# A change to a kernel

A Trainium2 kernel in raw Bass. Each change is traced through the code before it is run; then its result is given, and at the end why.

## The kernel

This version passes the check below. Parts that the changes do not touch are left out, as marked.

~~~python
from contextlib import ExitStack
import numpy as np
import concourse.bass as bass
from concourse import mybir
F32 = mybir.dt.float32
F32R = mybir.dt.float32r
I32 = mybir.dt.int32
U32 = mybir.dt.uint32
ALU = mybir.AluOpType
ACT = mybir.ActivationFunctionType
AX = mybir.AxisListType
P = 128
EPS = 1e-5
def at_least(eng, sem, value):
    if isinstance(value, int) and value <= 0:
        return
    eng.wait_ge(sem, value)
def apart(eng):
    eng.nop(nofuse=True)
def build(nc, x, Wqk_t, Wv_t, Wo_t, tau_t, Wqk_c, Wv_c, Wo_c, tau_c, ln1_w, ln1_b, ln2_w, ln2_b,
          gamma1, gamma2, router_W, router_b, W1, b1, W2, b2, out):
    NB, S, D = x.shape
    H = tau_t.shape[0]
    CH = tau_c.shape[0]
    DH = D // H
    CD = D // CH
    NE, _, F = W1.shape
    KC = D // P
    FC = F // P
    TOK = NB * S
    TILES = TOK // P
    TB = S // P
    GT = 4
    GROUPS = TILES // GT
    GN = GT * P
    GB = GROUPS // NB
    HC = P // DH
    SLOT_TILES = (TOK - NE) // P + NE
    VW = DH + 1
    NCHUNK = S // 512
    QK_SCALE = 1.0 / float(np.sqrt(DH))
    CQ_SCALE = 1.0 / float(np.sqrt(S))
    xt = x.rearrange("b (t p) d -> p (b t) d", p=P)
    outt = out.rearrange("b (t p) d -> p (b t) d", p=P)
    q_parts = nc.dram_tensor("q_parts", [2, NB * D, S], F32).ap()
    w_parts = nc.dram_tensor("w_parts", [2, NB * H, S], F32).ap()
    x_slots = nc.dram_tensor("x_slots", [SLOT_TILES * P, D], F32).ap()
    y_slots = nc.dram_tensor("y_slots", [SLOT_TILES * P, D], F32).ap()
    xn_rows = nc.dram_tensor("xn_rows", [P, TILES, D], F32).ap()
    a_turned = nc.dram_tensor("a_turned", [NB * D, S], F32).ap()
    b1_cols = nc.dram_tensor("b1_cols", [NE, P, FC], F32).ap()
    with ExitStack() as ctx:
        def sb(name, shape, dt=F32):
            return ctx.enter_context(nc.sbuf_tensor(name, shape, dt))
        def sem(name):
            return ctx.enter_context(nc.semaphore(name))
        ps = ctx.enter_context(nc.psum_tensor("ps", [P, 8, 512], F32))
        XNW = sb("XNW", [P, 3 * 2 * KC * F])
# ... lines 59 to 71 stand in the diff
        wvcT = sb("wvcT", [P, KC, D])
        l1w = sb("l1w", [P, KC])
        l1b = sb("l1b", [P, KC])
        l2w = sb("l2w", [P, D])
        l2b = sb("l2b", [P, D])
        g1r = sb("g1r", [P, D])
        g2r = sb("g2r", [P, D])
        tau_e = sb("tau_e", [P, NB * H])
        tauc = sb("tauc", [P, KC])
        tau_x = sb("tau_x", [1, NB * H * TB // 4])
        ones = sb("ones", [P, P])
        blockones = sb("blockones", [P, P])
        diag = sb("diag", [P, CD])
        gate = sb("gate", [P, TILES])
        pos_u = sb("pos_u", [P, TILES], U32)
        emap = sb("emap", [1, SLOT_TILES], I32)
        nhalf = sb("nhalf", [P, 2, GT])
        mv1 = sb("mv1", [P, 2, GT, 2])
        st1 = sb("st1", [P, 2, GT, 6])
        vv = sb("vv", [P, 2, 2, GT])
        ve1 = vv[:, :, 0]
        rs1 = sb("rs1", [P, 2, GT])
        rs_all = sb("rs_all", [P, 2, TILES])
        nmr = sb("nmr", [P, 2, GT])
        bq = sb("bq", [P, KC])
        bv = sb("bv", [P, D])
        bv_heads = bv[:, :].rearrange("p (h d) -> p h d", h=H)
        xg = sb("xg", [P, 2, GT, D])
        mid = ctx.enter_context(ExitStack())
        stat = mid.enter_context(nc.sbuf_tensor("stat", [P, 2, S], F32R))
        mov = mid.enter_context(nc.sbuf_tensor("mov", [P, 2, S // 2], F32R))
# ... lines 103 to 105 left out
            def take(shape, dt=F32):
                n = int(np.prod(shape))
                words = n if dt == F32 else n // 2
                v = area[:, at[0]:at[0] + words]
                at[0] += words
                assert at[0] <= area.shape[1], at[0]
                if dt != F32:
                    v = v.bitcast(dt)
                if len(shape) > 1:
                    names = "abcdef"[:len(shape)]
                    v = v.rearrange("p (" + " ".join(names) + ") -> p " + " ".join(names),
                                    **{k: s for k, s in zip(names, shape)})
                return v
            return take
        DEEP = 4
        probs = views(shared[:, :])([DEEP, S])
        take = views(shared[:, :])
        xng = take([2, GT, D])
        zg = take([2, GT, D])
        zT = take([2, KC, GN])
        l1bw = take([KC, P])
        rinv = take([TILES])
        qp = views(XN_REST)([2, 2, KC, GN])
        take = views(XN_REST[:, 2 * KC * GN:])
        wqk_raw = take([KC, D])
# ... lines 131 to 137 stand in the diff
        b2s = take([3, D])
        take = views(work[:, :])
        Vh = take([2, TB, VW])
        lent = take([2 * 2 * GN])
        wp = views(lent)([2, 2, GN])
        take_b = views(lent)
        o_rows = take_b([512])
        o_cols = take_b([512])
        hT = take_b([FC, P])
        rec = take([TB])
        big = take([2 * S])
        take_b = views(big)
        qf = take_b([KC, GN])
        sq = take_b([KC, GN])
        qr = take_b([KC, GN])
        wf = take_b([GN])
        wr = take_b([GN])
        spare = take([3 * GN])
        take_b = views(spare)
        lg = take_b([TILES, NE])
        ex = take_b([TILES, NE])
        mask = take_b([TILES, NE])
        cnt = take_b([TILES, NE])
        cum = take_b([TILES, NE])
# ... lines 162 to 168 stand in the diff
        s8i = take([NE]).bitcast(I32)
        io_i = take([SLOT_TILES]).bitcast(I32)
        io_k = take([SLOT_TILES])
        ek = take([SLOT_TILES, NE])
        ek1 = take([SLOT_TILES])
        io_e = take([NE])
        io_ei = take([NE]).bitcast(I32)
        b1row = take([P])
        b1T = take([NE * FC])
        xload = [sem("x_loaded0"), sem("x_loaded1")]
        const_loaded = sem("const_loaded")
        weights_loaded = sem("weights_loaded")
        late_loaded = sem("late_loaded")
        turned_loaded = sem("turned_loaded")
        pool_step = sem("pool_step")
        stats1_step = sem("stats1_step")
        shift_spread = sem("shift_spread")
        shifts_ready = sem("shifts_ready")
        shifts_taken = sem("shifts_taken")
        weights_scaled = sem("weights_scaled")
        neg_mean_ready = sem("neg_mean_ready")
        rinv_step = sem("rinv_step")
        w_rest_ready = sem("w_rest_ready")
        w_upper_ready = sem("w_upper_ready")
        rest_ready = sem("rest_ready")
        q2_ready = sem("q2_ready")
        dve_route_step = sem("dve_route_step")
        consts_made = sem("consts_made")
        zero_made = sem("zero_made")
        slots_zeroed = sem("slots_zeroed")
        var1_ready = sem("var1_ready")
        rstd1_ready = sem("rstd1_ready")
        xn_ready = sem("xn_ready")
        z_ready = sem("z_ready")
# ... lines 203 to 209 stand in the diff
        q_taken = sem("q_taken")
        q_split = sem("q_split")
        v_ready = sem("v_ready")
        v_taken = sem("v_taken")
        w_ready = sem("w_ready")
        w_taken = sem("w_taken")
        w_split = sem("w_split")
        q_stored = [sem("q_stored0"), sem("q_stored1")]
        w_stored = [sem("w_stored0"), sem("w_stored1")]
        b1_turned = sem("b1_turned")
        b1_copied = sem("b1_copied")
        b1_stored = sem("b1_stored")
        lg_ready = sem("lg_ready")
        routed = sem("routed")
        logits_shifted = sem("logits_shifted")
        logits_exp = sem("logits_exp")
        mask_ready = sem("mask_ready")
        ranks_ready = sem("ranks_ready")
        iota_rows = sem("iota_rows")
        rows_set = sem("rows_set")
# ... lines 230 to 240 left out
        def fill_stack(sp, i, hh):
            r0 = i * 2 * DH + hh * DH
            w = w_parts[:, bass.ds(i * 2 + hh, 1), :].rearrange("c h n -> (c h) n")
            for r in range(2):
                at = r * HALF
                for k, part in enumerate((0, 0, 1)):
                    sp.dma_start(stat_raw[at + k * DH:at + (k + 1) * DH, hh], q_parts[part, bass.ds(r0, DH), :]
                                 ).then_inc(stack_loaded[hh], 16)
                for k, part in enumerate((0, 1, 0)):
                    sp.dma_start(mov_raw[at + k * DH:at + (k + 1) * DH, hh].rearrange("d (k n) -> d k n", k=2),
                                 q_parts[part, bass.ds(r0, DH), :].rearrange("d (k r n) -> d r k n", r=2, k=2)[:, r]
# ... lines 252 to 255 left out
        def keep(G, par):
            nc.sync.wait_ge(xn_ready, G + 1)
            nc.sync.dma_start(XN[:, bass.ds(G * GT, GT), :], xng[:, par]).then_inc(xn_kept[par], 16)
            nc.sync.dma_start(xn_rows[:, bass.ds(G * GT, GT), :], xng[:, par]).then_inc(xn_kept[par], 16)
        def store_q(G, par):
            b, tok = G // GB, (G % GB) * GN
            nc.sync.wait_ge(q_split, G + 1)
            for part in range(2):
                nc.sync.dma_start(q_parts[part, bass.ds(b * D, D), bass.ds(tok, GN)]
                     .rearrange("(c p) n -> p c n", p=P), qp[:, par, part]).then_inc(q_stored[par], 16)
        def store_w(G, par):
            b, tok = G // GB, (G % GB) * GN
            nc.sync.wait_ge(w_split, G + 1)
            for c in range(KC):
                nc.sync.dma_start(w_parts[:, bass.ds(b * H + c * HC, HC), bass.ds(tok, GN)].rearrange("c h n -> h c n"),
                     wp[32 * c:32 * c + HC, par]).then_inc(w_stored[par], 16)
        def split_q(G, par):
            nc.vector.wait_ge(q_taken, 2 * G + 2)
            at_least(nc.vector, q_stored[par], 2 * 16 * (G // 2))
            nc.vector.scalar_tensor_tensor(qr, qf, SPLIT, qf, ALU.mult, ALU.subtract).then_inc(rest_ready, 1)
            nc.vector.wait_ge(rest_ready, G + 1)
            nc.vector.scalar_tensor_tensor(qp[:, par, 0], qf, SPLIT, qr, ALU.mult, ALU.subtract
                                   ).then_inc(q2_ready, 1)
            nc.vector.wait_ge(q2_ready, G + 1)
            nc.vector.tensor_tensor(qp[:, par, 1], qf, qp[:, par, 0], ALU.subtract).then_inc(q_split, 1)
        def split_w(G, par):
            rows = slice(0, 64)
            w = wp[rows, par]
            nc.vector.wait_ge(w_taken, G + 1)
            at_least(nc.vector, w_stored[par], 2 * 16 * (G // 2))
            nc.vector.scalar_tensor_tensor(wr[rows], wf[rows], SPLIT, wf[rows], ALU.mult, ALU.subtract
                                   ).then_inc(w_rest_ready, 1)
            nc.vector.wait_ge(w_rest_ready, G + 1)
            nc.vector.scalar_tensor_tensor(w[:, 0], wf[rows], SPLIT, wr[rows], ALU.mult, ALU.subtract
                                   ).then_inc(w_upper_ready, 1)
            nc.vector.wait_ge(w_upper_ready, G + 1)
            nc.vector.tensor_tensor(w[:, 1], wf[rows], w[:, 0], ALU.subtract).then_inc(w_split, 1)
        def fill_v(i, hh):
            head = 2 * i + hh
            nc.gpsimd.tensor_tensor(Vh[:, hh, :, 0:DH], V[:, bass.ds(head // H, 1), :, bass.ds(head % H, 1)]
# ... lines 296 to 301 stand in the diff
        with nc.Block() as block:
            @block.sync
            def _(sp):
                def load_x(G, par):
                    at_least(sp, xn_ready, G - 1)
                    at_least(sp, z_ready, G - 1)
                    sp.dma_start(xg[:, par], xt[:, bass.ds(G * GT, GT), :]).then_inc(xload[par], 16)
                load_x(0, 0)
                load_x(1, 1)
                def weight(dst, src):
                    sp.dma_start(dst, src).then_inc(weights_loaded, 16)
                def const(dst, src):
                    sp.dma_start(dst, src).then_inc(const_loaded, 16)
                weight(wqk_raw, Wqk_t.rearrange("(c p) n -> p c n", p=P))
                for c in range(KC):
                    weight(l1w[:, c:c + 1], ln1_w[c * P:(c + 1) * P].rearrange("(p a) -> p a", a=1))
                weight(wv_raw, Wv_t.rearrange("(c p) n -> p c n", p=P))
                for c in range(KC):
                    const(l1b[:, c:c + 1], ln1_b[c * P:(c + 1) * P].rearrange("(p a) -> p a", a=1))
                const(rw, router_W.rearrange("(c p) e -> p c e", p=P))
                const(rb, router_b.partition_broadcast(P))
                for b in range(NB):
                    const(tau_e[:, b * H:(b + 1) * H], tau_t.rearrange("h a b -> (h a b)").partition_broadcast(P))
# ... lines 325 to 330 left out
                sp.dma_start(b1row[0:NE * FC], b1.rearrange("e (c p) -> (e c) p", p=P)).then_inc(turned_loaded, 16)
# ... lines 332 to 337 left out
                for at in (AUX, HALF + AUX):
                    sp.dma_start(stat_raw[at:at + 2].rearrange("p a (k n) -> p (a k) n", n=P),
                                 ones[0:2, :].unsqueeze(1).broadcast_to([2, 2 * S // P, P])).then_inc(rows_set, 16)
                    sp.dma_start(mov_raw[at + 2:at + 4].rearrange("p a (k n) -> p (a k) n", n=P),
                                 ones[0:2, :].unsqueeze(1).broadcast_to([2, S // P, P])).then_inc(rows_set, 16)
                with sp.Fori(1, GB // 2) as it:
                    for par in range(2):
                        middle(2 * it + par, par)
                middle(GB, 0)
                keep(GB + 1, 1)
                load_x(GB + 3, 1)
                store_w(GB - 1, 1)
                sp.wait_ge(q_stored[0], 2 * 16 * GB // 2)
                sp.wait_ge(q_stored[1], 2 * 16 * GB // 2)
                for par in range(2):
                    sp.wait_ge(w_stored[par], 2 * 16 * GB // 2)
                sp.wait_ge(rows_set, 16 * 4)
                fill_stack(sp, 0, 0)
                store_q(GB, 0)
# ... lines 357 to 361 left out
            def _(pool):
# ... lines 363 to 367 left out
                nc.gpsimd.memset(sel[:, 0:HC], -0.5)
                nc.gpsimd.memset(sel[:, HC:], 0.0)
# ... lines 370 to 377 left out
                nc.gpsimd.affine_select(out=sel[:, 0:HC], in_=sel[:, 0:HC], compare_op=ALU.is_ge, fill=0.0,
# ... lines 379 to 381 left out
                                        compare_op=ALU.is_ge, fill=0.0, base=0, pattern=[[-CD, P // CD], [0, CD]],
                                        channel_multiplier=1).then_inc(pool_step, 1)
                pool.wait_ge(pool_step, 2)
                nc.gpsimd.affine_select(out=sel[:, 0:HC], in_=sel[:, 0:HC], compare_op=ALU.is_ge, fill=0.0,
                                        base=DH - 1, pattern=[[DH, HC]], channel_multiplier=-1)
                nc.gpsimd.affine_select(out=blockones[:, :].rearrange("p (a b) -> p a b", b=CD),
                                        in_=blockones[:, :].rearrange("p (a b) -> p a b", b=CD),
                                        compare_op=ALU.is_ge, fill=0.0, base=CD - 1, pattern=[[CD, P // CD], [0, CD]],
                                        channel_multiplier=-1)
                nc.gpsimd.tensor_copy(io_k[0:1], io_i[0:1]).then_inc(consts_made, 1)
                nc.gpsimd.iota(io_ei, pattern=[[1, NE]], base=0, channel_multiplier=0).then_inc(pool_step, 1)
                pool.wait_ge(pool_step, 3)
                nc.gpsimd.tensor_copy(io_e, io_ei).then_inc(iota_rows, 1)
                def rstd(G, par):
                    pool.wait_ge(var1_ready, G + 1)
                    nc.gpsimd.tensor_tensor(rs_all[:, :, bass.ds(G * GT, GT)], vv[:, par], nhalf[:, :, :], ALU.pow
                                            ).then_inc(rstd1_ready, 1)
                rstd(0, 0)
                rstd(1, 1)
                with pool.Fori(1, GROUPS // 2) as it:
# ... lines 402 to 408 stand in the diff
            def _(dve):
                def stats_x(G, par):
                    def step(n):
                        dve.wait_ge(stats1_step, G * 2 + n)
                        apart(dve)
                    dve.wait_ge(xload[par], 16 * (G // 2) + 16)
                    apart(dve)
                    for t in range(GT):
                        last = nc.vector.bn_stats(st1[:, par, t], xg[:, par, t])
                    last.then_inc(stats1_step, 1)
                    step(1)
                    for t in range(GT):
                        last = nc.vector.bn_aggr(mv1[:, par, t], st1[:, par, t])
                    last.then_inc(stats1_step, 1)
                    step(2)
                    nc.vector.tensor_scalar(vv[:, par, 0], mv1[:, par, :, 1], EPS, None, ALU.add)
                    nc.vector.tensor_scalar(vv[:, par, 1], mv1[:, par, :, 1], 1.0 + EPS, EPS * EPS,
                                            ALU.mult, ALU.add).then_inc(var1_ready, 1)
                def make_z(G, par):
                    dve.wait_ge(rstd1_ready, G + 1)
                    at_least(dve, xn_ready, G - 1)
                    nc.vector.scalar_tensor_tensor(nmr[:, par], mv1[:, par, :, 0], -1.0,
                                                   rs_all[:, 0, bass.ds(G * GT, GT)], ALU.mult, ALU.mult
                                                   ).then_inc(neg_mean_ready, 1)
                    at_least(dve, tr_ready, 2 * (G - 1))
                    for t in range(GT):
                        last = nc.vector.tensor_scalar(zg[:, par, t], xg[:, par, t], mv1[:, par, t, 0:1],
                                                       rs_all[:, 1, bass.ds(G * GT + t, 1)], ALU.subtract, ALU.mult)
# ... lines 437 to 440 left out
                        stats_x(G + 1, 1 - par)
                    if not first:
                        split_q(G - 1, 1 - par)
                    if not isinstance(G, int) or G >= 2:
                        split_w(G - 2, par)
                stats_x(0, 0)
                group(0, 0, first=True)
                dve.wait_ge(const_loaded, 16 * N_CONST)
                nc.vector.tensor_scalar(tau_e[:, :], tau_e[:, :], 2.0 * QK_SCALE, None, ALU.mult).then_inc(scales_made, 1)
                dve.wait_ge(scales_made, 1)
                nc.vector.tensor_copy(tau_x[:, :].rearrange("p (h k) -> p h k", k=TB // 4),
                                      tau_e[0:1, :].unsqueeze(2).broadcast_to([1, NB * H, TB // 4])).then_inc(tau_spread, 1)
                group(1, 1)
                with dve.Fori(1, GROUPS // 2 - 1) as it:
                    for par in range(2):
                        group(2 * it + par, par)
                group(GROUPS - 2, 0)
                group(GROUPS - 1, 1, last=True)
                nc.vector.reciprocal(rinv, rs_all[:, 1]).then_inc(rinv_step, 1)
# ... lines 460 to 467 stand in the diff
                                        ).then_inc(lg_ready, 1)
                split_w(GROUPS - 2, 0)
            @block.scalar
            def _(act):
                def make_xn(G, par):
                    act.wait_ge(neg_mean_ready, G + 1)
                    at_least(act, xn_kept[par], 32 * (G // 2))
                    for t in range(GT):
                        last = nc.scalar.activation(xng[:, par, t], xg[:, par, t], ACT.Identity,
                                                    bias=nmr[:, par, t:t + 1],
                                                    scale=rs_all[:, 0, bass.ds(G * GT + t, 1)])
                    last.then_inc(xn_ready, 1)
# ... lines 480 to 486 stand in the diff
                        act.wait_ge(q_ready, 2 * G + M + 1)
                        if M == 0:
                            at_least(act, q_split, G)
                            at_least(act, w_ready, G)
# ... lines 491 to 505 stand in the diff
                def finish(G, par, last=False):
                    if not last:
# ... lines 508 to 515 stand in the diff
                    nc.scalar.activation(wqk[:, c], wqk_raw[:, c], ACT.Identity, scale=l1w[:, c:c + 1])
                    last = nc.scalar.activation(wv[:, c], wv_raw[:, c], ACT.Identity, scale=l1w[:, c:c + 1])
                last.then_inc(weights_scaled, 1)
                act.wait_ge(consts_made, 1)
                act.wait_ge(const_loaded, 16 * N_CONST)
                for c in range(KC):
                    last = nc.scalar.activation(l1bw[:, c], ones[:, :], ACT.Identity, scale=l1b[:, c:c + 1])
                last.then_inc(shift_spread, 1)
                for k in range(KC):
                    take_turned(0, 0, k)
                act.wait_ge(shifts_ready, 1)
                nc.scalar.copy(bq[:, :], ps[:, 7, 0:KC]).then_inc(shifts_taken, 1)
                make_xn(0, 0)
                act.wait_ge(shifts_taken, 1)
                take_q(0, 0)
                act.wait_ge(shifts_ready, 2)
                nc.scalar.copy(bv[:, :], ps[:, 7, D:2 * D]).then_inc(shifts_taken, 1)
                finish(0, 0)
                group(1, 1)
                with act.Fori(1, GROUPS // 2 - 1) as it:
# ... lines 536 to 540 left out
            def _(pe):
                def turn(G, par, k):
                    if k == 0:
                        pe.wait_ge(z_ready, G + 1)
                    at_least(pe, tr_taken, 2 * (G - 1) + k + 1)
                    for t in range(GT):
                        last = nc.tensor.transpose(ps[:, k, t * P:(t + 1) * P],
                                                   zg[:, par, t, k * P:(k + 1) * P], ident[:, :])
                    last.then_inc(tr_ready, 1)
                def shift_q():
                    pe.wait_ge(weights_loaded, 16 * N_WEIGHTS)
                    pe.wait_ge(const_loaded, 16 * N_CONST)
                    for M in range(KC):
                        for c in range(KC):
                            last = nc.tensor.matmul(ps[:, 7, M:M + 1], wqk_raw[:, c, M * P:(M + 1) * P], l1b[:, c:c + 1],
                                                    start=(c == 0), stop=(c == KC - 1))
                    last.then_inc(shifts_ready, 1)
                def shift_v():
                    pe.wait_ge(shift_spread, 1)
                    pe.wait_ge(shifts_taken, 1)
                    for c in range(KC):
# ... lines 562 to 596 stand in the diff
                    product_q(G, par)
                    if first:
                        shift_v()
# ... lines 600 to 608 stand in the diff
                    turn(0, 0, k)
                shift_q()
                pe.wait_ge(weights_scaled, 1)
                group(0, 0, first=True)
                group(1, 1)
                with pe.Fori(1, GROUPS // 2 - 1) as it:
                    for par in range(2):
                        group(2 * it + par, par)
                group(GROUPS - 2, 0)
                group(GROUPS - 1, 1, last=True)
        take_w = views(XNW[:, :])
        w1s = take_w([3, KC, F])
        w2s = take_w([3, FC, D])
        b1s = take([3, FC])
        take_s = views(spare)
        xsT = take_s([3, KC, P])
        ysb = take_s([3, D])
        HEADS = NB * H
        LAST = HEADS * TB
        START = 48
        TILES_AT = 2 * TB + 2
# ... lines 630 to 711 left out
        def turn_o(head):
            at_least(nc.vector, o_ready, head)
            nc.vector.wait_ge(av_done, TB * (head + 1))
            nc.vector.transpose(o_rows, ps[:, AV]).then_inc(o_turned, 1)
        def norm_o(head):
# ... lines 717 to 720 left out
            nc.vector.tensor_tensor(o[:, :, 0:DH], o[:, :, 0:DH], rec.unsqueeze(2).broadcast_to([P, TB, DH]),
                                    ALU.mult).then_inc(o_scaled, 1)
            nc.vector.wait_ge(o_scaled, head + 1)
            at_least(nc.vector, o_stored, 16 * NCHUNK * head)
            nc.vector.transpose(o_cols, o_rows).then_inc(o_ready, 1)
        with nc.Block() as block:
            @block.sync
            def _(sp):
                def load_stack(head):
                    at_least(sp, logits_ready, 2 * TB * (head - 1))
                    fill_stack(sp, head // 2, head % 2)
                def load_tile(n):
                    tt = n % SLOTS
                    at_least(sp, y_taken, n - SLOTS + 1)
                    e = sp.value_load(emap[0:1, n:n + 1], min_val=0, max_val=NE - 1)
# ... lines 736 to 738 left out
                    get(w1s[:, tt], W1[bass.ds(e, 1)].rearrange("e (c p) f -> p (e c) f", p=P))
                    get(b1s[:, tt], b1_cols[bass.ds(e, 1)].rearrange("e p c -> (e p) c"))
                    get(w2s[:, tt], W2[bass.ds(e, 1)].rearrange("e (c p) n -> p (e c) n", p=P))
                    get(b2s[:, tt], b2[bass.ds(e, 1), :].broadcast_to([P, D]))
# ... lines 743 to 750 left out
                sp.dma_start(b1_cols.rearrange("e p c -> p e c"),
                             b1T.rearrange("p (e c) -> p e c", e=NE)).then_inc(b1_stored, 16)
# ... lines 753 to 767 left out
                for g in range(LAST):
                    if g == TB * (head - 1) and head < HEADS:
                        load_stack(head)
                        head += 1
                    if g == TILES_AT:
                        sp.wait_ge(routed, 1)
                        sp.wait_ge(b1_stored, 16)
                        sp.wait_ge(scattered, 16 * TILES)
# ... lines 776 to 780 left out
                sp.wait_ge(o_stored, 16 * NCHUNK * H)
                sp.wait_ge(v_copied, H)
                sp.dma_start(AT[:, 0], a_turned[0:D].rearrange("(c p) n -> p c n", p=P)).then_inc(at_loaded[0], 16)
# ... lines 784 to 786 left out
            def _(pool):
                def copy_v(head):
                    at_least(pool, av_done, TB * (head - 1))
# ... lines 790 to 795 left out
                for t in range(TILES):
                    if t == TILES // 2:
                        copy_v(2)
                        store_o(0)
                    nc.gpsimd.indirect_dma_start(x_slots, bass.IndirectOffsetOnAxis(ap=pos_u[:, t:t + 1], axis=0),
# ... lines 801 to 804 left out
                for g in range(2 * TB, LAST):
                    if g % TB == 0:
                        head = g // TB - 1
# ... lines 808 to 815 left out
            def _(act):
# ... lines 817 to 821 left out
                def four(q, route=False):
                    act.reg_load(head_scale, tau_bits[0:1, bass.ds(q, 1)])
                    for k in range(DEEP):
                        g = DEEP * q + k
                        if route and k == 2:
                            act.wait_ge(logits_shifted, 1)
                            nc.scalar.activation(ex, lg, ACT.Exp).then_inc(logits_exp, 1)
                        if route and k == 3:
                            act.wait_ge(b1_turned, 1)
                            nc.scalar.copy(wvcT[:, :, :], ps[:, RING + 1].rearrange("p (a b) -> p a b", a=KC))
                            nc.scalar.copy(b1T, ps[:, RING, 0:NE * FC]).then_inc(b1_copied, 1)
                        for half in range(2):
                            act.wait_ge(logits_ready, 2 * g + half + 1)
                            if half == 0:
                                at_least(act, av_done, g - DEEP + 1)
# ... lines 837 to 844 left out
            def _(dve):
                nc.vector.memset(ps[:, AV], 0.0).then_inc(o_cleared, 1)
                def take_unit(u, use):
# ... lines 848 to 859 left out
                    elif kind == "y" and u[2] == FC - 1:
                        dve.wait_ge(y_ready, n + 1)
                        at_least(dve, y_stored[n % SLOTS], 16 * (n // SLOTS))
# ... lines 863 to 869 left out
                def over_experts(v):
                    return v.unsqueeze(2).broadcast_to([P, TILES, NE])
                def over_tiles(v):
                    return v.unsqueeze(1).broadcast_to([P, TILES, NE])
                mx, sm, pm, idx = (s32[:, k] for k in range(4))
                dve.wait_ge(lg_ready, 1)
                mark(nc.vector.tensor_reduce(mx, lg, AX.X, ALU.max))
                nc.vector.tensor_tensor(lg, lg, over_experts(mx), ALU.subtract).then_inc(logits_shifted, 1)
# ... lines 878 to 884 left out
                mark(nc.vector.tensor_tensor(lg, ex, over_experts(gate[:, :]), ALU.is_equal))
                dve.wait_ge(consts_made, 1)
                dve.wait_ge(iota_rows, 1)
                mark(nc.vector.tensor_scalar(s8[:, 0], io_e, float(NE), None, ALU.add))
                mark(nc.vector.scalar_tensor_tensor(lg, lg, -float(NE), over_tiles(s8[:, 0]), ALU.mult, ALU.add))
                mark(nc.vector.tensor_reduce(idx, lg, AX.X, ALU.min))
                nc.vector.tensor_tensor(mask, over_tiles(io_e), over_experts(idx), ALU.is_equal).then_inc(mask_ready, 1)
                dve.wait_ge(ranks_ready, 1)
                mark(nc.vector.tensor_copy(cnt, ps[:, Y, TILES * NE:2 * TILES * NE].rearrange("p (t e) -> p t e", e=NE)))
                for e in range(NE):
                    last = nc.vector.tensor_tensor_scan(cum[:, :, e], ones[:, 0:TILES], cnt[:, :, e], 0.0,
                                                        ALU.mult, ALU.add)
                mark(last)
                mark(nc.vector.tensor_scalar(s8[:, 1], cum[:, TILES - 1], float(P - 1), None, ALU.add))
# ... lines 899 to 901 left out
                mark(nc.vector.tensor_tensor_scan(s8[:, 3], ones[:, 0:NE], s8[:, 2], 0.0, ALU.mult, ALU.add))
# ... lines 903 to 906 left out
                mark(nc.vector.tensor_tensor(cum, ps[:, Y, 0:TILES * NE].rearrange("p (t e) -> p t e", e=NE), cum, ALU.add))
                mark(nc.vector.tensor_tensor(cum, cum, mask, ALU.mult))
                mark(nc.vector.tensor_reduce(mx, cum, AX.X, ALU.add))
                ends = s8[0:1, 3].unsqueeze(1).broadcast_to([1, SLOT_TILES, NE])
                mark(nc.vector.tensor_tensor(ek[0:1], io_k[0:1].unsqueeze(2).broadcast_to([1, SLOT_TILES, NE]), ends,
                                             ALU.is_ge))
                mark(nc.vector.tensor_reduce(ek1[0:1], ek[0:1], AX.X, ALU.add))
                mark(nc.vector.tensor_scalar(ek1[0:1], ek1[0:1], float(NE - 1), None, ALU.min))
# ... lines 915 to 922 left out
                for g in range(LAST):
                    if g % TB == 0 and g > 0:
                        turn_o(g // TB - 1)
                    for u in plan[g]:
                        take_unit(u, use)
                    if g % TB == 0 and g > 0:
                        norm_o(g // TB - 1)
            @block.tensor
            def _(pe):
                def logits(g):
                    hh, m = g // TB % 2, g % TB
                    if m == 0:
                        pe.wait_ge(stack_loaded[hh], 16 * STACK_DMAS * (g // (2 * TB) + 1))
                    for half in range(2):
                        at_least(pe, probs_ready, 2 * g + half - 1)
# ... lines 938 to 943 left out
                def values(g):
                    hh, m = g // TB % 2, g % TB
                    if m == 0:
                        pe.wait_ge(v_copied, g // TB + 1)
                        at_least(pe, o_turned, g // TB)
                    pe.wait_ge(probs_ready, 2 * g + 2)
                    for j in range(NCHUNK):
                        last = nc.tensor.matmul(ps[32 * j:32 * j + VW, AV], Vh[:, hh, m],
                                                probs[:, g % DEEP, j * 512:(j + 1) * 512],
                                                start=(m == 0), stop=(m == TB - 1), tile_position=(0, 32 * j))
                    last.then_inc(av_done, 1)
                def expert(u, use):
                    kind, n = u[0], u[1]
                    slot = n % SLOTS
                    if kind == "y":
                        f = u[2]
                        pe.wait_ge(ring_taken, use[("h", n, f)] + 1)
                        if f == 0:
                            at_least(pe, y_taken, n)
# ... lines 963 to 968 left out
                    if kind == "x":
                        c, k = u[2], use[("x", n)]
                        if c == 0:
                            at_least(pe, ring_taken, k - 1)
# ... lines 973 to 977 left out
                    else:
                        f, c = u[2], u[3]
                        k = use[("h", n, f)]
                        if c == 0:
                            at_least(pe, ring_taken, k - 1)
# ... lines 983 to 990 left out
                def weights_turned():
                    pe.wait_ge(turned_loaded, 16 * 2)
                    nc.tensor.transpose(ps[:, RING, 0:NE * FC], b1row[0:NE * FC], ident[0:NE * FC, 0:NE * FC])
# ... lines 994 to 998 left out
                def ranks():
                    pe.wait_ge(b1_copied, 1)
                    pe.wait_ge(mask_ready, 1)
                    picks, n = mask.rearrange("p t e -> p (t e)"), TILES * NE
# ... lines 1003 to 1019 left out
        late = sb("late", [P, 15616])
        take = views(late[:, :])
        a2T = [take([TOK])]
        a2g = take([2, GT, D])
        pblk = take([NB, KC, P])
        dd = take([NB, KC, CD])
        dm = take([NB, KC, CD])
        ll = take([NB, KC, CD])
        c4 = take([NB, 3, KC])
# ... lines 1029 to 1032 left out
        gram = take_m([NB, KC, D])
        t1 = take_m([NB, KC, D])
        rr = take_m([NB, KC, D])
        mb = take_m([NB, KC, D])
# ... lines 1037 to 1074 left out
        with nc.Block() as block:
            @block.sync
            def _(sp):
                def load(G, par):
                    sp.wait_ge(x_added, G - 1)
                    sp.dma_start(xg[:, par], xt[:, bass.ds(G * GT, GT), :]).then_inc(x_again[par], 16)
                def store(G):
                    sp.wait_ge(fin_taken, 2 * G + 2)
                    sp.dma_start(outt[:, bass.ds(G * GT, GT), :], XN[:, bass.ds(G * GT, GT)]).then_inc(out_stored, 16)
                load_xn(2)
                sp.wait_ge(o_stored, 16 * NCHUNK * NB * H)
                sp.wait_ge(v_copied, NB * H)
                for j in range(NCHUNK):
                    at = slice(j * 512, (j + 1) * 512)
                    sp.dma_start(AT[:, 1, :, at], a_turned[D:2 * D, at].rearrange("(c p) n -> p c n", p=P)
# ... lines 1090 to 1097 left out
            def _(pool):
# ... lines 1099 to 1108 left out
                for G in range(GROUPS):
# ... lines 1110 to 1115 left out
                    for t in range(G * GT, (G + 1) * GT):
                        nc.gpsimd.indirect_dma_start(YG[:, t], None, y_slots,
                                                     bass.IndirectOffsetOnAxis(ap=pos_u[:, t:t + 1], axis=0)
# ... lines 1119 to 1122 left out
            def _(act):
                def take_a2(G, par):
                    for c in range(KC):
                        act.wait_ge(ring3_ready, use_a2(G) + c + 1)
                        nc.scalar.copy(a2T[c][:, G * GN:(G + 1) * GN], ps[:, c]).then_inc(ring3_taken, 1)
                def take_gram(b):
                    act.wait_ge(gram_done, GB * (b + 1))
                    bank = ps[:, 4 + b].rearrange("p (c n) -> p c n", c=KC)
                    nc.scalar.copy(gram[:, b], bank).then_inc(gram_copied, 1)
                    act.wait_ge(corner_turned, b + 1)
                    nc.scalar.copy(gram[:, b, 1, 0:P], bank[:, 1, 0:P]).then_inc(gram_copied, 1)
                def take_t(b):
                    act.wait_ge(t_ready, b + 1)
                    nc.scalar.copy(t1[:, b].rearrange("p c n -> p (c n)"), ps[:, T_BANK[b]]).then_inc(t_copied, 1)
# ... lines 1137 to 1139 left out
                def take_r(b):
                    act.wait_ge(r_ready, b + 1)
                    nc.scalar.copy(rr[:, b].rearrange("p c n -> p (c n)"), ps[:, R_BANK[b]]).then_inc(r_copied, 1)
                def stage_f(G, par):
                    at_least(act, fin_ready, 2 * (G - 1))
                    nc.scalar.copy(a2s[:, par, 0], a2T[0][:, bass.ds(G * GN, GN)])
                    nc.scalar.copy(a2s[:, par, 1], a2T[1][:, bass.ds(G * GN, GN)]).then_inc(staged, 1)
                for G in range(GB):
# ... lines 1148 to 1166 left out
                with act.Fori(GB // 2, GROUPS // 2) as it:
# ... lines 1168 to 1170 left out
            def _(dve):
                turn_o(HEADS - 1)
                dve.wait_ge(o_turned, NB * H)
                nc.vector.memset(ps[:, 4:6], 0.0).then_inc(gram_cleared, 1)
                norm_o(HEADS - 1)
                def tile(v, G, t):
                    return v[:, bass.ds(G * GT + t, 1)].rearrange("p a d -> p (a d)")
                def add_expert(G, par):
                    dve.wait_ge(x_added, G + 1)
                    for t in range(GT):
                        last = nc.vector.scalar_tensor_tensor(tile(XN, G, t), tile(YG, G, t),
                                                              gate[:, bass.ds(G * GT + t, 1)], tile(XN, G, t),
# ... lines 1183 to 1185 left out
                def make_x1(G, par):
# ... lines 1187 to 1189 left out
                    for k in range(2):
                        dve.wait_ge(wo_ready, 2 * G + k + 1)
                        xv = XN[:, bass.ds(G * GT + 2 * k, 2)]
# ... lines 1193 to 1204 left out
                def make_a2(G, par):
                    at_least(dve, gram_done, G - 1)
# ... lines 1207 to 1261 left out
                def final(G, par):
                    add_expert(G, par)
                    for k in range(2):
                        dve.wait_ge(fin_ready, 2 * G + k + 1)
                        xv = XN[:, bass.ds(G * GT + 2 * k, 2)]
# ... lines 1267 to 1270 left out
                for G in range(GB + 1):
# ... lines 1272 to 1283 left out
                dve.wait_ge(gathered, 16 * TILES)
# ... lines 1285 to 1292 left out
                with dve.Fori(GB // 2, GROUPS // 2) as it:
# ... lines 1294 to 1296 left out
            def _(pe):
                def project(G, par):
                    b, at = G // GB, (G % GB) * GN
                    pe.wait_ge(at_loaded[b], 16 if b == 0 else 16 * NCHUNK)
                    for k in range(2):
                        at_least(pe, x1_ready, 2 * (G - 1) + k + 1)
                        for t in range(2):
                            cols = slice(at + (2 * k + t) * P, at + (2 * k + t + 1) * P)
                            for c in range(KC):
                                last = nc.tensor.matmul(ps[:, 2 + k, t * D:(t + 1) * D], AT[:, b, c, cols], wo[:, c],
                                                        start=(c == 0), stop=(c == KC - 1))
                        last.then_inc(wo_ready, 1)
                def turn_a2(G, par):
                    pe.wait_ge(a2_ready, G + 1)
                    for c in range(KC):
                        at_least(pe, ring3_taken, use_a2(G) + c - 1)
# ... lines 1313 to 1316 left out
                def gram_of(G, par):
                    pe.wait_ge(a2_ready, G + 1)
                    bank = ps[:, 4 + G // GB]
# ... lines 1320 to 1328 left out
                def product_t(b):
                    pe.wait_ge(gram_copied, 2 * b + 2)
                    for M in range(KC):
                        for c in range(KC):
                            last = nc.tensor.matmul(ps[:, T_BANK[b], M * D:(M + 1) * D], gram[:, b, c, M * P:(M + 1) * P],
                                                    wqkc[:, c], start=(c == 0), stop=(c == KC - 1))
                    last.then_inc(t_ready, 1)
                def product_dots(b):
                    pe.wait_ge(t_copied, b + 1)
                    at_least(pe, alg_shifted, b)
                    for M in range(KC):
                        for c in range(KC):
                            last = nc.tensor.matmul(ps[:, D_BANK[b], M * P:(M + 1) * P],
                                                    wqkc[:, c, M * P:(M + 1) * P], t1[:, b, c, M * P:(M + 1) * P],
# ... lines 1343 to 1348 left out
                def product_r(b):
                    pe.wait_ge(p_ready, b + 1)
                    at_least(pe, r_copied, b)
# ... lines 1352 to 1362 left out
                def finals(G, par):
                    b = G // GB
                    pe.wait_ge(staged, G + 1)
                    for k in range(2):
                        at_least(pe, fin_taken, 2 * (G - 2) + k + 1)
                        for t in range(2):
                            for c in range(KC):
                                last = nc.tensor.matmul(ps[:, FIN[par] + k, t * D:(t + 1) * D],
                                                        a2s[:, par, c, (2 * k + t) * P:(2 * k + t + 1) * P],
                                                        mb[:, bass.ds(b, 1), c].rearrange("p a n -> p (a n)"),
# ... lines 1373 to 1381 left out
                for G in range(GB):
# ... lines 1383 to 1411 left out
                with pe.Fori(GB // 2, GROUPS // 2) as it:
# ... lines 1413 to 1435 left out
~~~

## The check

Each version is built for the chip and then run in the instruction-level simulator with its race detector on. The run must end, and the outputs must be finite and agree with the reference within bounds. A version can fail by a data race, a semaphore race, a deadlock, NaN or inf, wrong values, a read of memory that it has not written, or a refusal by the build. The simulator fills memory that was never written with NaN and refuses most reads of bytes that still belong to an earlier tile. The race detector takes semaphore waits and drains, with what follows from them, as order. Queue order serves between TensorE's matmuls and transposes, except in the row-tile case below; on another engine it does not order a compute instruction's write after an earlier compute instruction's read, whatever the distance. It also counts as data races, when nothing orders them, two engines on one PSUM bank and 32-partition quadrant, reads included; two matmuls from different row tiles of one tiling mode into one bank and quadrant; and two Pool instructions in which different Q7 cores both read or both write the same 16 partitions, the cores being counted from each operand's start partition. A wait on an engine's compute instruction covers its earlier compute instructions. Most reads of SBUF or PSUM bytes last written under another tensor's name are refused, padding included.

## Change 1, to the kernel above

~~~diff
--- before.py
+++ after.py
@@ -59,13 +59,15 @@
         XN = XNW[:, 0:TILES * D].rearrange("p (t d) -> p t d", t=TILES)
         XN_REST = XNW[:, TILES * D:]
         shared = sb("shared", [P, TILES * D])
-        Vflat = sb("V", [P, NB * TB * D])
-        V = Vflat[:, :].rearrange("p (b m h d) -> p b m h d", b=NB, m=TB, h=H)
-        V_rows = Vflat[:, :].rearrange("p (b t n) -> p b t n", b=NB, t=TB)
-        AT = Vflat[:, :].rearrange("p (b c n) -> p b c n", b=NB, c=KC)
+        VR = D + NE
+        Vflat = sb("V", [P, NB * TB * VR])
+        V_rows = Vflat[:, :].rearrange("p (b m n) -> p b m n", b=NB, m=TB)
+        V = V_rows[:, :, :, 0:D].rearrange("p b m (h d) -> p b m h d", h=H)
+        raw_lg = Vflat[:, :].rearrange("p (t n) -> p t n", n=VR)[:, :, D:VR]
+        AT = Vflat[:, 0:NB * KC * S].rearrange("p (b c n) -> p b c n", b=NB, c=KC)
         YG = shared[:, :].rearrange("p (t d) -> p t d", t=TILES)
         ident = sb("ident", [P, P])
-        early = sb("early", [P, 3 * KC * D])
+        early = sb("early", [P, 3 * KC * D + KC * NE])
         wo = sb("wo", [P, KC, D])
         wqkc = sb("wqkc", [P, KC, D])
         woc = sb("woc", [P, KC, D])
@@ -131,7 +133,8 @@
         wv_raw = take([KC, D])
         take = views(early[:, :])
         wqk = take([KC, D])
-        wv = take([KC, D])
+        wvr = take([KC, VR])
+        wv, rw = wvr[:, :, 0:D], wvr[:, :, D:VR]
         wvc = take([KC, D])
         take = views(early[:, :])
         xs = take([3, D])
@@ -162,7 +165,6 @@
         zero = take([D])
         sel = take([32])
         tri = take([P])
-        rw = take([KC, NE])
         rb = take([NE])
         s32 = take([4, TILES])
         s8 = take([6, NE])
@@ -203,7 +205,6 @@
         xn_kept = [sem("xn_kept0"), sem("xn_kept1")]
         tr_ready = sem("tr_ready")
         tr_taken = sem("tr_taken")
-        router_done = sem("router_done")
         q_ready = sem("q_ready")
         scales_made = sem("scales_made")
         tau_spread = sem("tau_spread")
@@ -296,6 +297,8 @@
                                     .rearrange("p b m h d -> p (b h m) d"),
                                     bv_heads[:, bass.ds(head % H, 1)].broadcast_to([P, TB, DH]), ALU.add
                                     ).then_inc(v_copied, 1)
+        V_BANK = (2, 5, 6, 7)
+        W_BANK = 4
         N_CONST = 4 + NB
         N_WEIGHTS = 4
         N_LATE = 7 + CH
@@ -402,7 +405,7 @@
                     for par in range(2):
                         rstd(2 * it + par, par)
                 pool.wait_ge(scales_made, 1)
-                pool.wait_ge(v_taken, 2 * GB)
+                pool.wait_ge(v_taken, GT * GB)
                 fill_v(0, 0)
                 fill_v(0, 1)
             @block.vector
@@ -460,8 +463,8 @@
                 dve.wait_ge(rinv_step, 1)
                 nc.vector.tensor_tensor(rinv, rinv, rs_all[:, 0], ALU.mult).then_inc(rinv_step, 1)
                 dve.wait_ge(rinv_step, 2)
-                dve.wait_ge(router_done, GROUPS)
-                nc.vector.tensor_tensor(lg, ps[:, 2, 0:TILES * NE].rearrange("p (t e) -> p t e", e=NE),
+                dve.wait_ge(v_taken, GT * GROUPS)
+                nc.vector.tensor_tensor(lg, raw_lg,
                                         rinv.unsqueeze(2).broadcast_to([P, TILES, NE]), ALU.mult).then_inc(rinv_step, 1)
                 dve.wait_ge(rinv_step, 3)
                 nc.vector.tensor_tensor(lg, lg, rb.unsqueeze(1).broadcast_to([P, TILES, NE]), ALU.add
@@ -480,7 +483,7 @@
                 def take_turned(G, par, k):
                     act.wait_ge(tr_ready, 2 * G + k + 1)
                     if k == 0:
-                        at_least(act, v_ready, 2 * (G - 1))
+                        at_least(act, v_ready, GT * (G - 1))
                     nc.scalar.copy(zT[:, par, k], ps[:, k]).then_inc(tr_taken, 1)
                 def take_q(G, par):
                     for M in range(KC):
@@ -491,15 +494,14 @@
                         nc.scalar.activation(sq[:, M], ps[:, 3 + M], ACT.Square, bias=bq[:, M:M + 1])
                         nc.scalar.activation(qf[:, M], ps[:, 3 + M], ACT.Identity, bias=bq[:, M:M + 1]
                                              ).then_inc(q_taken, 1)
-                def take_v(G, k):
-                    b, m0 = G // GB, (G % GB) * GT
-                    act.wait_ge(v_ready, 2 * G + k + 1)
-                    nc.scalar.copy(V_rows[:, bass.ds(b, 1), bass.ds(m0 + 2 * k, 2)].rearrange("p b m n -> p (b m n)"),
-                                   ps[:, 5 + k]).then_inc(v_taken, 1)
+                def take_v(G, t):
+                    act.wait_ge(v_ready, GT * G + t + 1)
+                    nc.scalar.copy(V_rows[:, bass.ds(G // GB, 1), bass.ds((G % GB) * GT + t, 1)]
+                                   .rearrange("p b m n -> p (b m n)"), ps[:, V_BANK[t], 0:VR]).then_inc(v_taken, 1)
                 def take_w(G, par):
                     act.wait_ge(w_ready, G + 1)
                     at_least(act, w_split, G)
-                    nc.scalar.copy(wf[0:64], ps[0:64, 7]).then_inc(w_taken, 1)
+                    nc.scalar.copy(wf[0:64], ps[0:64, W_BANK]).then_inc(w_taken, 1)
                 def group(G, par, last=False):
                     take_q(G, par)
                     finish(G, par, last)
@@ -508,8 +510,8 @@
                         make_xn(G + 1, 1 - par)
                         take_turned(G + 1, 1 - par, 0)
                         take_turned(G + 1, 1 - par, 1)
-                    take_v(G, 0)
-                    take_v(G, 1)
+                    for t in range(GT):
+                        take_v(G, t)
                     take_w(G, par)
                 act.wait_ge(weights_loaded, 16 * N_WEIGHTS)
                 for c in range(KC):
@@ -562,35 +564,27 @@
                         last = nc.tensor.matmul(ps[:, 7, D:2 * D], l1bw[:, c], wv_raw[:, c],
                                                 start=(c == 0), stop=(c == KC - 1))
                     last.then_inc(shifts_ready, 1)
-                def router(G, par):
-                    for t in range(GT):
-                        for c in range(KC):
-                            last = nc.tensor.matmul(ps[:, 2, bass.ds((G * GT + t) * NE, NE)],
-                                                    zT[:, par, c, t * P:(t + 1) * P], rw[:, c],
-                                                    start=(c == 0), stop=(c == KC - 1))
-                    last.then_inc(router_done, 1)
                 def product_q(G, par):
                     pe.wait_ge(tr_taken, 2 * G + 2)
                     for M in range(KC):
                         at_least(pe, q_taken, 2 * (G - 1) + M + 1)
+                        if M == W_BANK - 3:
+                            at_least(pe, w_taken, G)
                         for c in range(KC):
                             last = nc.tensor.matmul(ps[:, 3 + M], wqk[:, c, M * P:(M + 1) * P], zT[:, par, c],
                                                     start=(c == 0), stop=(c == KC - 1))
                         last.then_inc(q_ready, 1)
-                def product_v(G, par, k):
-                    at_least(pe, v_taken, 2 * (G - 1) + k + 1)
-                    for t in range(2):
-                        for c in range(KC):
-                            last = nc.tensor.matmul(ps[:, 5 + k, t * D:(t + 1) * D],
-                                                    zT[:, par, c, (2 * k + t) * P:(2 * k + t + 1) * P], wv[:, c],
-                                                    start=(c == 0), stop=(c == KC - 1))
+                def product_v(G, par, t):
+                    at_least(pe, v_taken, GT * (G - 1) + t + 1)
+                    for c in range(KC):
+                        last = nc.tensor.matmul(ps[:, V_BANK[t], 0:VR], zT[:, par, c, t * P:(t + 1) * P], wvr[:, c],
+                                                start=(c == 0), stop=(c == KC - 1))
                     last.then_inc(v_ready, 1)
                 def product_w(G):
                     pe.wait_ge(q_taken, 2 * G + 2)
                     pe.wait_ge(shifts_taken, 2)
-                    at_least(pe, w_taken, G)
                     for c in range(KC):
-                        last = nc.tensor.matmul(ps[32 * c:32 * (c + 1), 7], sel, sq[:, c], start=True, stop=True,
+                        last = nc.tensor.matmul(ps[32 * c:32 * (c + 1), W_BANK], sel, sq[:, c], start=True, stop=True,
                                                 tile_position=(0, 32 * c))
                     last.then_inc(w_ready, 1)
                 def group(G, par, first=False, last=False):
@@ -600,9 +594,8 @@
                     if not last:
                         turn(G + 1, 1 - par, 0)
                         turn(G + 1, 1 - par, 1)
-                    router(G, par)
-                    product_v(G, par, 0)
-                    product_v(G, par, 1)
+                    for t in range(GT):
+                        product_v(G, par, t)
                     product_w(G)
                 pe.wait_ge(consts_made, 1)
                 for k in range(KC):
~~~

### Trace

1. The diff, in its order.
   - V buffer: row width goes from D to VR = D+NE. `V`, `V_rows` and `AT` are re-cut and `raw_lg` is new. `early` grows by KC*NE words.
   - `wvr` holds `wv` and `rw` side by side in `early`, and `rw` leaves its former place.
   - Semaphore `router_done` goes.
   - `V_BANK = (2, 5, 6, 7)` and `W_BANK = 4` are new.
   - Pool waits `v_taken` GT*GB.
   - DVE reads `raw_lg` after `v_taken` GT*GROUPS.
   - ACT: `take_turned` waits GT*(G-1), `take_v` goes per tile, `take_w` reads bank 4.
   - PE: `router` goes, `product_q` gains a `w_taken` wait, `product_v` goes per tile with N = VR, `product_w` writes bank 4 and loses its own `w_taken` wait.
   - The group loops run t = 0..3.

2. Sizes. `ps[:, RING + 1]` split with a=KC into `wvcT` [P,KC,D] gives KC*D = 512, so D = 256 and KC = 2. `probs` [4,S] fills `shared` of TILES*D words, which fits NB = 2, S = 2048, TB = 16, TILES = 32, GROUPS = 8, GB = 4. NE is not printed, but `2 * TILES * NE` columns in one bank give NE ≤ 8. With NE = 8, VR = 264 and one product is 1056 bytes, inside a 2 KiB bank. The growth is about 1 KiB of SBUF. The size of `work` is left out, so no total can be formed.

3. `early`: wqk 512 + wvr 528 + wvc 512 = 1552 = 1536 + 16 words, so the assert in `take` holds. In the second block xs covers 0..767 and b2s ends the 1536 words. Now wvc lies at 1040..1551 and overlaps b2s slots 1 and 2, as it did at 1024..1535. The relation between these two is unchanged.

4. Who writes `rw`? `const(rw, router_W...)` sends a DMA into columns D:VR of `wvr`, and ACT writes `wv` columns 0:D. PE waits `const_loaded` in `shift_q` and `weights_scaled` before group 0. Both parts of `wvr[:, c]` are therefore written before the first `product_v`, under the name `early`.

5. V layout. The row for tile G*4+t is written as 264 contiguous words. `raw_lg` picks columns 256..263 of row t, the same t order as the old `(G * GT + t) * NE`. DVE waits `v_taken` 32, which is the whole count of 8*4. `fill_v(0, ..)` needs b = 0, groups 0..3, that is 16 increments, and the wait is GT*GB = 16. These agree.

6. `AT` over V. AT[:,0] covers words 0..4095 and V of b = 0 covers 0..4223. It is loaded after `v_copied` H, and all b = 0 heads have been copied by then. AT[:,1] covers 4096..8191, touches the tails of both batches, and waits `v_copied` NB*H. `raw_lg` is read in the earlier block. Nothing collides.

7. zT reuse. `take_turned(G, .., 0)` waits `v_ready` GT*(G-1). For G = 2 that is 4, so every product_v of group 0 is complete, and product_q(0) is covered as earlier PE work. For G = 7 it is 24, group 5's last. The separate router reads are gone, so this closes.

8. Bank 4 is shared by q (M = 1) and w. PE order in a group is product_q, then product_w after `q_taken` 2G+2. That count means ACT has read banks 3 and 4 for this G. The next product_q at M = 1 waits `w_taken` G, so take_w(G-1) has read bank 4. For G = 0 the wait is skipped and nothing precedes. Bank 4 is ordered both ways.

9. Does the moved `w_taken` wait make a cycle? product_q(G) waits for take_w(G-1). ACT needs `w_ready` G (PE's group G-1) and `w_split` G-1, from DVE's split_w(G-2) in its group G. That follows split_q(G-1), needing `q_taken` 2G, and stats_x(G+1), whose load needs `xn_ready` G and `z_ready` G. The xn comes from finish(G-1), before take_w(G-1) on ACT. None of these needs product_q(G), so no cycle appears in the printed lines.

10. Bank 2 was the router's and is now used only by V tile 0. The first write is at G = 0, and later ones wait `v_taken` 4(G-1)+1, for example 1 at G = 1. Banks 5 and 6 follow with 2 and 3. These are ordered.

11. Bank 7 is used by V tile 3 and also by the shift products. `shift_q` writes `ps[:, 7, 0:KC]`. `shift_v` writes `ps[:, 7, D:2 * D]`, columns 256..511, and increments `shifts_ready` to 2. ACT then runs `nc.scalar.copy(bv[:, :], ps[:, 7, D:2 * D]).then_inc(shifts_taken, 1)`, bringing `shifts_taken` to 2. Who waits for 2? Only `product_w`, by `pe.wait_ge(shifts_taken, 2)`. In the old code its target was bank 7, so that wait protected the bank.

12. PE in group(0, 0, first=True) now runs product_q(0), shift_v(), turn(1,1,0), turn(1,1,1), product_v(0,0,0..3), product_w(0). For t = 3 the wait is `at_least(pe, v_taken, GT * (G - 1) + t + 1)` = 4*(-1)+4 = 0, and `at_least` returns without a wait. The matmul then writes bank 7, columns 0..263, with start at c = 0.

13. Could an earlier PE wait imply the bv copy? The shift_v waits are `shift_spread` 1 and `shifts_taken` 1; the second is the bq copy, before the bv copy. turn(1) waits `z_ready` 2 and `tr_taken` 1 and 2. Those two increments come from take_turned(0,0,0) and (0,0,1), before the bq copy. For `z_ready` 2, make_z(1) waits `rstd1_ready` 2 from Pool (statistics only), with `xn_ready` 0 and `tr_ready` 0 skipped. DVE's preceding work is group 0 and the tau lines after `const_loaded`. Lines 437-440 are left out, but what is printed of DVE's group 0 needs nothing after the bv copy. The ACT event that follows the bv copy, make_xn(1), gives `xn_ready` 2, and turn(1) does not use it. No path from the bv copy to product_v(0,0,3) appears.

14. Consequence. PE's write to bank 7 on all four quadrants is unordered with ACT's read of the same bank. The Trainium skill's PSUM page states that two engines on one bank and quadrant at once are a collision, reads included, with no arbitration. Columns 256..263 also overlap byte for byte, so bv for the first eight features may take the raw router logits of tile 3.

15. Weighing. Layout, counts, zT reuse and bank 4 close. Bank 7 in group 0 is open whatever the timing, because the missing order is structural. Spoiled bv values would be a second effect of the same overlap and depend on the schedule. The forecast is a data race between product_v(0, 0, 3) and the bv copy.

Verdict before the run: it fails with a data race (chance of passing: 4 in 100).

### Result

The version failed with a data race.

~~~text
PsumBankConflict: PSUM bank conflict (core 0): PE WRITE(ps) and the earlier Activation READ(ps) both use PSUM bank 7, partitions 0-31, and nothing orders them: the earlier instruction is Activation instruction #18 and engine PE is only synchronized with Activation instructions through #9.
Prior Instruction I-617 : ACT TensorCopy wait:S[shifts_ready]>=2 out=[dt.float32@bv_set:[[256, 128], [1, 256]]] in=[dt.float32@ps_set+3840:[[4096, 128], [1, 256]]]  update:S[shifts_taken]++1
Current Instruction I-1014 :  PE Matmult out=[dt.float32@ps_set+3584:[[4096, 128], [1, 264]]] in=[dt.float32@early_set+512:[[1552, 128], [1, 264]], dt.float32@shared_set+4480:[[8192, 128], [1, 128]]] start_tensor_calc=True stop_tensor_calc=False tile_size=(128, 128) tile_position=(0, 0) 
~~~

## Trying a fix

Step 12 found it: I-1014 writes bank 7 (offset 3584, 264 columns) in `product_v(0, 0, 3)`; I-617, Activation #18, reads `bv` at 3840 = 3584 + 256. PE is synchronized only through #9. The first tile-3 product needs `shifts_taken` 2 before its write.

~~~diff
--- before.py
+++ after.py
@@ -577,4 +577,6 @@
                 def product_v(G, par, t):
                     at_least(pe, v_taken, GT * (G - 1) + t + 1)
+                    if V_BANK[t] == 7:
+                        pe.wait_ge(shifts_taken, 2)
                     for c in range(KC):
                         last = nc.tensor.matmul(ps[:, V_BANK[t], 0:VR], zT[:, par, c, t * P:(t + 1) * P], wvr[:, c],
~~~

The second `shifts_taken` increment comes from the `bv` copy itself, so the bank 7 write follows that read. The copy needs `shift_v` and `take_q(0, 0)`, whose PE work precedes the new wait, so no cycle appears. Later groups find the count already at 2. The main risk is a second fault behind this one, in left-out block-two waits or the relaid V buffer; the printed counts for both agree. Chance of passing: 86 in 100.

The patched version passed the check.

The run confirms that the added wait orders the tile 3 product after the `bv` copy, and the relaid V buffer and bank 4 pass with it; the patched version was not run on a chip. It is a cure. In group 0 PE now waits for that copy before tile 3, while tiles 0 to 2 go ahead. The old wait in `product_w` stays, now redundant. The try's "reads `bv` at 3840" names the wrong tensor: by the message I-617 reads `ps` at 3840 and writes `bv`.

## Why change 1 failed

The rule is the check's, and the Trainium skill's PSUM page agrees: two engines on one bank and quadrant at once collide, reads included. Before the change `product_w` was the next to write bank 7, behind its own wait for the second `shifts_taken`. The change moved that write to bank 4, gave bank 7 to tile 3 of `product_v`, and left the wait after `product_v`. On a chip the page reports a `PSUM_COLLISION` error and wrong data for such an overlap (not run).

The trace in hindsight. The forecast was right, and steps 11 to 13 decided it: the only wait for 2 stood in `product_w`, and the tile 3 guard came to 0.

Step 6 is false in "touches the tails of both batches". `AT[:, 1]` is words 4096..8191, while V of b = 1 is 4224..8447. It takes the last 128 words of batch 0 and all but the last 256 of batch 1. The wait it names still covers this.

Step 9 is false in "The xn comes from finish(G-1)". `xn_ready` G comes from `make_xn(G-1)`, called in `finish(G-2)` for G of 2 or more and directly for G = 1. That is earlier still, so its conclusion stands.

The result settles NE = 8 (264 columns) and the missing path. Steps 9 and 13 leaned on DVE group lines left out; the passing run of the patched version shows no cycle there.

To carry over. When a PSUM product moves to another bank, list every earlier user of that bank in the same quadrants, one-time setup reads included, and check that a wait, direct or implied by others, puts each other engine's last access before the first new write, since a guard that counts trips is empty on the first one.
